# A change to a kernel

A Trainium2 kernel in raw Bass. Each change is traced through the code before it is run; then its result is given, and at the end why.

## The inputs

From the reference program:

~~~python
kernel_name = 'mk_gps_d2_gnn_r32_e562d3'
~~~

The reference program's inputs, by name, type and shape:

~~~text
x: float32 [625, 256]
src: int32 [20000]
dst: int32 [20000]
L0_gnn_W_l: float32 [256, 256]
L0_gnn_W_r: float32 [256, 256]
L0_gnn_att: float32 [4, 64]
L0_gnn_bias: float32 [256]
L0_gnn_gamma: float32 [256]
L0_gnn_beta: float32 [256]
L0_mix_ln1_g: float32 [256]
L0_mix_ln1_b: float32 [256]
L0_mix_Wx: float32 [256, 256]
L0_mix_bx: float32 [256]
L0_mix_Wq: float32 [32, 4]
L0_mix_Wk: float32 [32, 4]
L0_mix_Wv: float32 [32, 32]
L0_mix_Wo: float32 [256, 256]
L0_mix_bo: float32 [256]
L0_mix_ln2_g: float32 [256]
L0_mix_ln2_b: float32 [256]
L0_mix_W1: float32 [256, 1024]
L0_mix_b1: float32 [1024]
L0_mix_W2: float32 [1024, 256]
L0_mix_b2: float32 [256]
L0_ffn_gate_w: float32 [256, 16]
L0_ffn_gate_b: float32 [16]
L0_ffn_w1: float32 [16, 256, 512]
L0_ffn_w2: float32 [16, 256, 512]
L0_ffn_w3: float32 [16, 512, 256]
L1_gnn_Wq: float32 [256, 256]
L1_gnn_bq: float32 [256]
L1_gnn_Wk: float32 [256, 256]
L1_gnn_bk: float32 [256]
L1_gnn_Wv: float32 [256, 256]
L1_gnn_bv: float32 [256]
L1_gnn_Wskip: float32 [256, 256]
L1_gnn_bskip: float32 [256]
L1_gnn_Wgate: float32 [1, 768]
L1_gnn_bgate: float32 [1]
L1_gnn_ln_w: float32 [256]
L1_gnn_ln_b: float32 [256]
L1_gnn_prelu_a: float32 []
L1_mix_kln_weight: float32 [8, 1, 32]
L1_mix_kln_bias: float32 [8, 1, 32]
L1_mix_vln_weight: float32 [8, 1, 32]
L1_mix_vln_bias: float32 [8, 1, 32]
L1_ffn_ln1_w: float32 [256]
L1_ffn_ln2_w: float32 [256]
L1_ffn_wq: float32 [256, 256]
L1_ffn_wk: float32 [128, 256]
L1_ffn_wv: float32 [128, 256]
L1_ffn_wo: float32 [256, 256]
L1_ffn_router_w: float32 [8, 256]
L1_ffn_w1: float32 [8, 682, 256]
L1_ffn_w2: float32 [8, 256, 682]
L1_ffn_w3: float32 [8, 682, 256]
~~~

## The kernel

This version passes the check below. Parts that the changes do not touch are left out, as marked.

~~~python
from contextlib import ExitStack
import numpy as np
import concourse.bass as bass
from concourse import mybir
ALU = mybir.AluOpType
ACT = mybir.ActivationFunctionType
AX = mybir.AxisListType
F32 = mybir.dt.float32
BF16 = mybir.dt.bfloat16
FP16 = mybir.dt.float16
I32 = mybir.dt.int32
U32 = mybir.dt.uint32
N, D, E = 625, 256, 20000
P, T = 125, 5
K2 = D // 128
CHUNKS = [(0, 375, (0, 1, 2)), (375, 250, (3, 4))]
H = 4
HD = D // H
# ... lines 19 to 21 left out
NBLK = 8
DH = D // NBLK
# ... lines 24 to 29 left out
BANKS = 8
VW = 96
# ... lines 32 to 54 left out
SLOTS = 128
# ... lines 56 to 74 left out
class Chain:
    def __init__(self, eng, sem, base=0):
        self.eng, self.sem, self.base, self.n = eng, sem, base, 0
    def note(self, ins):
        self.n += 1
        return ins.then_inc(self.sem, 1)
    def fence(self):
        self.eng.wait_ge(self.sem, self.base + self.n)
    def link(self, ins):
        self.note(ins)
        self.fence()
ARENA = 18436
def build(nc, x_in, src_in, dst_in, vec0_in, vec1_in, fb_in, w0_in, w1_in, w2_in, mixw_in, exp0_in, exp0o_in,
          exp1_in, exp1o_in, exp1r_in, rope_in, out):
    ctx = ExitStack()
    with ctx:
        sems = {}
        def sem(name):
            if name not in sems:
                sems[name] = ctx.enter_context(nc.semaphore(name))
            return sems[name]
# ... lines 96 to 102 left out
        vec = sb("vec", [P, V_SIZE])
# ... lines 104 to 114 left out
        x, xn, ta, tb, tc, td, te = (sb(n, [P, T, D]) for n in ("x", "xn", "ta", "tb", "tc", "td", "te"))
        xlr = sb("xlr", [P, T, 2 * D])
        fa, fb_, fc, fd = (sb(n, [128, K2, N]) for n in ("fa", "fb", "fc", "fd"))
        kvbd = sb("kvbd", [NBLK * KR, D])
        ckv = sb("ckv", [128, K2, 128])
        stats, mv, rstd = sb("stats", [P, T, 6]), sb("mv", [P, T, 2]), sb("rstd", [P, T])
        hstat = sb("hstat", [P, 4, T * NBLK])
# ... lines 122 to 136 left out
        before = sb("before", [P, P], BF16)
# ... lines 138 to 144 left out
        gpart, gate = sb("gpart", [P, 3, T]), sb("gate", [P, T])
# ... lines 146 to 153 left out
        nmask = sb("nmask", [P, T, N], BF16)
# ... lines 155 to 192 left out
        banks = [ctx.enter_context(nc.psum_tensor(f"bank{b}", [128, 512], F32)) for b in range(BANKS)]
        full = [sem(f"full{b}") for b in range(BANKS)]
        free = [sem(f"free{b}") for b in range(BANKS)]
# ... lines 196 to 198 left out
        ticket = {}
        def V(layer, name):
            i = VECS[layer].index(name) * D
            return vec[:, i:i + D].unsqueeze(1).to_broadcast([P, T, D])
        def Vt(layer, name, width=D):
            i = VECS[layer].index(name) * D
            return vec[:, i:i + width]
# ... lines 206 to 208 left out
        def got(eng, name):
            b, n, _ = ticket[name if isinstance(name, tuple) else (name,)]
            eng.wait_ge(full[b], n)
            return banks[b], free[b]
        def read_out(eng, *key):
            last = {}
            for name, (b, _, n) in ticket.items():
                if name[:len(key)] == key:
                    last[b] = max(last.get(b, 0), n)
            assert last, key
            for b, n in last.items():
                eng.wait_ge(free[b], n)
# ... lines 221 to 224 left out
        all_tiles = lambda m: T
# ... lines 226 to 242 left out
        def _(pe):
            def group(name):
                b = ring["at"] % ring["n"]
                ring["at"] += 1
                return bank_for(name, b)
            def bank_for(name, b):
                if uses[b]:
                    pe.wait_ge(free[b], uses[b])
# ... lines 251 to 254 left out
            def all_free():
                for b in range(BANKS):
                    pe.wait_ge(free[b], uses[b])
            def to_fm(name, src):
                for k in range(K2):
                    for c, (off, w, tiles) in enumerate(CHUNKS):
                        bank, done = group((name, k, c))
                        for t in tiles:
                            mm = pe.transpose(bank[:, t * P - off:t * P - off + P],
                                              src[:, t, k * 128:(k + 1) * 128], ident[0:P, 0:P])
                        mm.then_inc(done, 1)
            def linear_tm(name, f, rhs, width, ks=K2):
                for t in range(T):
                    bank, done = group((name, t))
                    for k in range(ks):
                        mm = pe.matmul(bank[0:P, 0:width], f[:, k, t * P:(t + 1) * P], rhs(k),
                                       start=(k == 0), stop=(k == ks - 1))
                    mm.then_inc(done, 1)
            def linear_fm(name, f, weights, m_tiles, ks=K2):
                for m in range(m_tiles):
                    for c, (off, w, _) in enumerate(CHUNKS):
                        bank, done = group((name, m, c))
                        for k in range(ks):
                            mm = pe.matmul(bank[:, 0:w], W(weights, k)[:, m * 128:(m + 1) * 128],
                                           f[:, k, off:off + w], start=(k == 0), stop=(k == ks - 1))
                        mm.then_inc(done, 1)
# ... lines 281 to 293 left out
            for t in range(T):
                bank, done = group(("qv", t))
                for k in range(K2):
                    mm = pe.matmul(bank[0:P, k * 144:k * 144 + 144], fc[:, k, t * P:(t + 1) * P],
                                   mixw[:, :, :].rearrange("p a b -> p (a b)"), start=True, stop=True)
                mm.then_inc(done, 1)
            for c, (off, w, _) in enumerate(CHUNKS):
                bank, done = group(("kT", c))
                for k in range(K2):
                    mm = pe.matmul(bank[0:32, 0:w], mixk[:, k, :], fc[:, k, off:off + w],
                                   start=(k == 0), stop=(k == 1))
                mm.then_inc(done, 1)
            pe.wait_ge(sem("ksoft"), 1)
            bank, done = group("kN")
            for t in range(T):
                mm = pe.transpose(bank[0:P, t * 32:t * 32 + 32], fd[0:32, 0, t * P:(t + 1) * P], ident[0:32, 0:32])
            mm.then_inc(done, 1)
            pe.wait_ge(sem("qsoft"), 1)
            for c, (off, w, tiles) in enumerate(CHUNKS):
                bank, done = group(("qT", c))
                for t in tiles:
                    mm = pe.transpose(bank[0:32, t * P - off:t * P - off + P], te[:, t, 0:32], ident[0:P, 0:P])
                mm.then_inc(done, 1)
            read_out(pe, "kN")
            read_out(pe, "qv")
            bank, done = group("kv")
            for t in range(T):
                mm = pe.matmul(bank[0:32, 0:D], te[:, t, 32:64], td[:, t, :], start=(t == 0), stop=(t == T - 1))
            mm.then_inc(done, 1)
            read_out(pe, "kv")
            read_out(pe, "qT")
            for m in range(K2):
                for c, (off, w, _) in enumerate(CHUNKS):
                    bank, done = group(("qkv", m, c))
                    pe.matmul(bank[:, 0:w], kvbd[:, m * 128:(m + 1) * 128], fd[0:32, 1, off:off + w],
                              start=True, stop=True).then_inc(done, 1)
# ... lines 330 to 350 left out
            with pe.Fori(0, NG // 4) as i:
                for b in range(4):
                    s = b % 2
                    pe.wait_ge(sem("onehot"), i * 4 + (b + 1))
                    for j in range(G):
                        for m in range(T):
# ... lines 357 to 360 left out
                            mm = pe.matmul(rest, lhsT, oh[:, s, 0, j, 512:N], start=False, stop=False,
                                           skip_group_check=True)
                    mm.then_inc(sem("onehot_used"), 1)
            zeros(False).then_inc(sem("counted"), 1)
            pe.wait_ge(sem("counts_out"), 1)
            def attend(name, scores, v_rows, tiles_of):
                ring["n"] = 6
                def turn(i):
                    pe.wait_ge(sem(name + "_prob"), i + 1)
                    for c, off, w, tiles in chunks_upto(tiles_of(steps[i][0])):
                        bank, done = group((name, "pT", i, c))
                        for t in tiles:
                            mm = pe.transpose(bank[0:P, t * P - off:t * P - off + P],
                                              prob[:, i % 3, t * P:(t + 1) * P], ident[0:P, 0:P])
                        mm.then_inc(done, 1)
                def sum_v(i):
                    m, h = steps[i]
                    b = 6 + m % 2
                    if h == 0 and uses[b]:
                        pe.wait_ge(free[b], uses[b])
                    read_out(pe, name, "pT", i)
                    for t in range(tiles_of(m)):
                        mm = pe.matmul(banks[b][0:P, h * 128:h * 128 + VW], probT[:, i % 3, t * P:(t + 1) * P],
                                       v_rows(t, h), start=(t == 0), stop=(t == tiles_of(m) - 1))
                    mm.then_inc(sem(name + "_sum"), 1)
                    if h == H - 1:
                        uses[b] += 1
                        ticket[(name, "agg", m)] = (b, 0, uses[b])
                if scores:
                    scores(0, *steps[0])
                for i in range(len(steps) + 3):
                    if i + 1 < len(steps) and scores:
                        scores(i + 1, *steps[i + 1])
                    if 2 <= i < len(steps) + 2:
                        turn(i - 2)
                    if i >= 3:
                        sum_v(i - 3)
                ring["n"] = BANKS
            attend("l0", None, lambda t, h: xlr[:, t, h * HD:h * HD + VW], all_tiles)
            def experts(name, nblk, units, w_in, w_out, n_out):
                nu = len(units)
                def row_nodes(b, s):
                    pe.wait_ge(sem(name + "_sel"), b + 1)
                    after(pe, sem(name + "_ids"), b)
                    for q in range(2 * T):
                        mm = pe.matmul(banks[7][:, 0:2], sel[:, s, q, :], node_id[:, q % T, :], start=(q == 0),
                                       stop=(q == 2 * T - 1))
                    mm.then_inc(sem(name + "_nodes"), 1)
                def turn_rows(b, s):
                    pe.wait_ge(sem(f"{name}_xs{s}"), (b - s) * 8 + 16)
                    after(pe, sem(name + "_xsT"), b)
                    for k in range(K2):
                        mm = pe.transpose(banks[0][:, k * 128:(k + 1) * 128], xs[:, s, k * 128:(k + 1) * 128],
                                          ident[:, :])
                    mm.then_inc(sem(name + "_turned"), 1)
                def hidden(b, s):
                    pe.wait_ge(sem(f"{name}_in{s}"), (b - s) * 8 + 16)
                    pe.wait_ge(sem(name + "_xsT"), b + 1)
                    for j, tiles in enumerate(units):
                        buf = j if nu == 2 else s
                        after(pe, sem(name + "_mul"), b * nu + (j - 1))
                        for q in range(2):
                            for i, (m, rows) in enumerate(tiles):
                                for k in range(K2):
                                    mm = pe.matmul(banks[1 + 2 * q + buf][0:rows, i * SLOTS:(i + 1) * SLOTS],
                                                   w_in(s, q, k, m, rows), xsT[:, s, k, :],
                                                   start=(k == 0), stop=(k == 1))
                        mm.then_inc(sem(name + "_hid"), 1)
                def output(b, s):
# ... lines 430 to 433 left out
                    for m, rows in flat:
                        mm = pe.matmul(banks[5 + s][:, 0:D], hid[0:rows, s, m, :], w_out(s, m), start=(m == 0),
                                       stop=(m == len(flat) - 1))
                    mm.then_inc(sem(name + "_out"), 1)
# ... lines 438 to 451 left out
            def ranks(name, ne):
                pe.wait_ge(sem(name + "_picked"), 1)
                for what, m in (("rank", before), ("total", ones16)):
                    bank, done = group((name, what))
                    pe.matmul(bank[0:P, 0:T * NE0], m[:, :], pick16[:, :, :].rearrange("p t e -> p (t e)"),
                              start=True, stop=True).then_inc(done, 1)
            pe.wait_ge(sem("xn1"), T)
            to_fm("xnT1", xn)
            read_out(pe, "xnT1")
            linear_tm("gate0", fa, lambda k: W("gate0", k), NE0)
            ranks("e0", NE0)
            experts("e0", NBLK0, UNITS0,
                    lambda s, q, k, m, rows: exw[:, s, (q * 2 + k) * HID0 + m * HT0:(q * 2 + k) * HID0 + m * HT0 + rows],
                    lambda s, m: exo[:, s, m * D:(m + 1) * D], 1)
            pe.wait_ge(sem("xn2"), T)
            to_fm("xnT2", xn)
            read_out(pe, "xnT2")
            pe.wait_ge(sem("w1_in"), 16)
# ... lines 470 to 489 stand in the diff
            def l1_scores(i, m, h):
                k = h // 2
                for c, (off, w, _) in enumerate(CHUNKS):
                    bank, done = group(("l1", "s", i, c))
                    pe.matmul(bank[0:P, 0:w], fc[:, k, m * P:(m + 1) * P], fq[:, k, h % 2, off:off + w],
# ... lines 495 to 500 stand in the diff
            for name in ("aq", "aqr", "ak", "akr"):
                linear_fm(name, fa, name, K2)
            linear_tm("av", fa, lambda k: W("av", k), 128)
            pe.wait_ge(sem("roped"), 12)
            read_out(pe, "av")
            def l2_scores(i, m, h):
                g = h // 2
                for c, off, w, _ in chunks_upto(m + 1):
                    bank, done = group(("l2", "s", i, c))
                    pe.matmul(bank[0:P, 0:w], fq[:, g, h % 2, m * P:(m + 1) * P], fc[:, g, off:off + w],
                              start=True, stop=True).then_inc(done, 1)
            attend("l2", l2_scores, lambda t, h: td[:, t, (h // 2) * HD:(h // 2) * HD + VW], causal_tiles)
            read_out(pe, "l2", "agg")
            to_fm("yT", te)
            read_out(pe, "yT")
            linear_tm("ao", fa, lambda k: W("ao", k), D)
            pe.wait_ge(sem("flat"), 1)
            to_fm("flatT", ta)
            read_out(pe, "flatT")
            linear_tm("gate1", fa, lambda k: W("gate1", k), NE1)
# ... lines 521 to 525 left out
        def _(dve):
            own = Chain(dve, sem("dve_own"))
            v = nc.vector
            def inverse_root(dst, src, times, plus):
                n = dst.shape[1]
                val, bits, sq = root[:, 0, 0:n], root[:, 1, 0:n], root[:, 2, 0:n]
                own.link(v.tensor_scalar(val, src, times, plus, ALU.mult, ALU.add))
                own.link(v.tensor_scalar(bits.bitcast(I32), val.bitcast(I32), 1, None, ALU.logical_shift_right))
                own.link(v.tensor_scalar(dst.bitcast(I32), bits.bitcast(I32), -1.0, float(0x5F3759DF), ALU.mult,
                                         ALU.add))
                for _ in range(3):
                    own.link(v.tensor_tensor(sq, dst, dst, ALU.mult))
                    own.link(v.scalar_tensor_tensor(sq, sq, -0.5, val, ALU.mult, ALU.mult))
                    own.link(v.scalar_tensor_tensor(dst, sq, 1.5, dst, ALU.add, ALU.mult))
            def layernorm(src, dst, eps, done, stats_of=range(T)):
                for t in stats_of:
                    own.note(v.bn_stats(stats[:, t, :], src[:, t, :]))
                own.fence()
                for t in range(T):
                    own.note(v.bn_aggr(mv[:, t, :], stats[:, t, :]))
                own.fence()
                inverse_root(rstd[:, :], mv[:, :, 1], 1.0, eps)
                for t in range(T):
                    v.tensor_scalar(dst[:, t, :], src[:, t, :], mv[:, t, 0:1], rstd[:, t:t + 1], ALU.subtract,
                                    ALU.mult).then_inc(done[0], 1)
                dve.wait_ge(done[0], done[1])
            def affine(dst, layer, g, b, done):
                own.link(v.tensor_tensor(dst[:, :, :], dst[:, :, :], V(layer, g), ALU.mult))
                v.tensor_tensor(dst[:, :, :], dst[:, :, :], V(layer, b), ALU.add).then_inc(done, 1)
            def rmsnorm(src, dst, weight, junk, done):
                for t in range(T):
                    own.note(v.tensor_tensor_reduce(junk[:, t, :], src[:, t, :], src[:, t, :], 1.0 / D, 0.0, ALU.mult,
                                                    ALU.add, rsum[:, t:t + 1]))
                own.fence()
                inverse_root(rstd[:, :], rsum[:, :], 1.0, 1e-6)
                for t in range(T):
                    ins = v.scalar_tensor_tensor(dst[:, t, :], src[:, t, :], rstd[:, t:t + 1], Vt(1, weight), ALU.mult,
                                                 ALU.mult)
                ins.then_inc(done, 1)
            def from_fm(name, dst):
                for c, (off, w, _) in enumerate(CHUNKS):
                    bank, freed = got(dve, (name, 1, c))
                    v.tensor_copy(dst[:, 1, off:off + w], bank[:, 0:w]).then_inc(freed, 1)
# ... lines 569 to 572 left out
            def score_group(g, b, ch):
# ... lines 574 to 583 left out
                v.tensor_reduce(sc_ring[:, s, :, :].rearrange("p g h -> p (g h)"),
                                zl.rearrange("p (a c) -> p a c", c=HD), AX.X, ALU.add).then_inc(sem("scored"), 1)
# ... lines 586 to 604 left out
            layernorm(x, xn, 1e-5, (sem("xn0"), T))
# ... lines 606 to 614 left out
            for t in range(T):
                bank, freed = got(dve, ("lr", t))
                v.tensor_copy(xlr[:, t, :], bank[0:P, :]).then_inc(freed, 1)
            layernorm(xn, ta, 1e-5, (sem("ln1"), T))
            dve.wait_ge(sem("vec0_in"), 16)
            affine(ta, 0, "ln1_g", "ln1_b", sem("mixh"))
# ... lines 621 to 639 left out
            v.tensor_scalar(kstat[:, 1:2], kstat[:, 0:1], -1.0, None, ALU.mult).then_inc(sem("kmax"), 1)
            own.fence()
            q4 = te[:, :, 0:32].rearrange("p t (h r) -> p t h r", h=NBLK)
            qst = hstat[:, 0, :].rearrange("p (t h) -> p t h", t=T)
            qsu = hstat[:, 1, :].rearrange("p (t h) -> p t h", t=T)
            def spread(a):
                return a.unsqueeze(3).to_broadcast([P, T, NBLK, KR])
            own.link(v.tensor_reduce(qst, q4, AX.X, ALU.max))
            v.tensor_tensor(q4, q4, spread(qst), ALU.subtract).then_inc(sem("qshift"), 1)
            dve.wait_ge(sem("kexp"), 1)
            own.link(v.reciprocal(kstat[:, 0:1], kstat[:, 2:3]))
            v.tensor_scalar(fd[0:32, 0, :], fd[0:32, 0, :], kstat[:, 0:1], None, ALU.mult).then_inc(sem("ksoft"), 1)
            dve.wait_ge(sem("qexp"), 1)
            own.link(v.tensor_reduce(qst, q4, AX.X, ALU.add))
            own.link(v.reciprocal(qsu, qst))
            v.tensor_tensor(q4, q4, spread(qsu), ALU.mult).then_inc(sem("qsoft"), 1)
            score_early(1)
            bank, freed = got(dve, "kN")
            v.tensor_copy(te[:, :, 32:64], bank[0:P, 0:160].rearrange("p (t r) -> p t r", t=T))\
                .then_inc(freed, 1)
            for c, (off, w, _) in enumerate(CHUNKS):
                bank, freed = got(dve, ("qT", c))
                v.tensor_copy(fd[0:32, 1, off:off + w], bank[0:32, 0:w]).then_inc(freed, 1)
            bank, freed = got(dve, "kv")
            dve.wait_ge(sem("blocks"), 1)
            v.tensor_tensor(kvbd[:, :], bank[0:32, 0:D], block4[:, :], ALU.mult)\
                .then_inc(freed, 1)
            for c, (off, w, _) in enumerate(CHUNKS):
                bank, freed = got(dve, ("qkv", 1, c))
                v.tensor_copy(fb_[:, 1, off:off + w], bank[:, 0:w]).then_inc(freed, 1)
            for t in range(T):
                bank, freed = got(dve, ("attn", t))
                v.tensor_tensor(tb[:, t, :], bank[0:P, 0:D], tb[:, t, :], ALU.add).then_inc(freed, 1)
            read_out(dve, "attn")
            score_early(2)
            layernorm(tb, ta, 1e-5, (sem("ln2"), T))
            affine(ta, 0, "ln2_g", "ln2_b", sem("h2"))
            own.link(v.tensor_tensor(tb[:, :, :], tb[:, :, :], V(0, "b2"), ALU.add))
            from_fm("h2T", fb_)
            score_early(3, 4)
            for t in range(T):
                bank, freed = got(dve, ("m2", t))
                v.tensor_tensor(tb[:, t, :], bank[0:P, 0:D], tb[:, t, :], ALU.add).then_inc(freed, 1)
            read_out(dve, "m2")
# ... lines 684 to 688 left out
                        onehots(o + (b * per + c), c % 2)
            dve.wait_ge(sem("iotas"), 4)
            scores_and_onehots(EARLY, 4, 0, 2, early)
            with dve.Fori(0, PACED) as i:
                scores_and_onehots(i * 4 + (EARLY + 4), 4, i * 8 + 8, 2,
                                   Chain(dve, sem("edge_own"), i * (4 * EDGE_LINKS) + (EARLY + 4) * EDGE_LINKS))
            for z in range(EARLY + 4 + 4 * PACED, NG):
                score_group(z, z, Chain(dve, sem("edge_own"), z * EDGE_LINKS))
            REST = N - 512
            dve.wait_ge(sem("counted"), 1)
            dve.wait_ge(sem("zeros_out"), T * 16)
            for m in range(T):
                own.note(v.tensor_copy(cnt[:, m, 0:512], banks[m][0:P, :]))
            own.note(v.tensor_copy(cnt[:, 0:4, 512:N], banks[5][0:P, 0:4 * REST].rearrange("p (m n) -> p m n", m=4)))
            v.tensor_copy(cnt[:, 4, 512:N], banks[6][0:P, 0:REST]).then_inc(sem("counts_out"), 1)
# ... lines 704 to 710 stand in the diff
                        dve.wait_ge(sem(name + "_prob"), i - 2)
                    take_scores(i, m, h)
                    v.tensor_scalar(rneg[:, i:i + 1], rmx[:, i:i + 1], -1.0, None, ALU.mult)\
                        .then_inc(sem(name + "_max"), 1)
                def weights(i):
                    if not weigh:
                        return
                    m, h = steps[i]
                    dve.wait_ge(sem(name + "_exp"), i + 1)
                    if i >= 3:
                        read_out(dve, name, "pT", i - 3)
                    v.tensor_tensor_reduce(prob[:, i % 3, :], expd[:, i % 3, :], cnt[:, m, :], 1.0, 0.0, ALU.mult,
                                           ALU.add, rden[:, i:i + 1]).then_inc(sem(name + "_prob"), 1)
                def normalize(m):
                    cols = slice(m * H, (m + 1) * H)
                    dve.wait_ge(sem(name + "_prob"), (m + 1) * H)
                    own.link(guard(rrec[:, cols], rden[:, cols]))
                    own.link(v.reciprocal(rrec[:, cols], rrec[:, cols]))
                    dve.wait_ge(sem(name + "_sum"), (m + 1) * H)
                    b = 6 + m % 2
                    v.tensor_tensor(dst[:, m, :].rearrange("p (h c) -> p h c", h=H),
# ... lines 732 to 737 stand in the diff
                        maxima(i)
                    if i >= 2:
# ... lines 740 to 745 stand in the diff
                dve.wait_ge(sem(f"sdense{m % 2}"), 16 * (m // 2 + 1))
                v.tensor_tensor_reduce(masked[:, i % 3, :], sdense[:, m % 2, :, h], nmask[:, m, :], 1.0, -3e38,
                                       ALU.add, ALU.max, rmx[:, i:i + 1]).then_inc(sem("l0_taken"), 1)
                dve.wait_ge(sem("l0_taken"), i + 1)
            def from_banks(name, mask, scale, tiles_of):
                def take(i, m, h):
                    parts = chunks_upto(tiles_of(m))
                    for c, off, w, _ in parts:
                        bank, freed = got(dve, (name, "s", i, c))
                        v.tensor_tensor_reduce(
                            masked[:, i % 3, off:off + w], bank[0:P, 0:w], mask(m, off, w), scale, -3e38,
                            ALU.add, ALU.max, (rmx if c == 0 else rmx_a)[:, i:i + 1]).then_inc(freed, 1)
                    read_out(dve, name, "s", i)
                    if len(parts) == 2:
                        own.link(v.tensor_tensor(rmx[:, i:i + 1], rmx[:, i:i + 1], rmx_a[:, i:i + 1], ALU.max))
                return take
            attend("l0", l0_take, all_tiles, True,
                   lambda o, a: v.tensor_scalar(o, a, 1e-16, None, ALU.add), te)
            own.link(v.tensor_tensor(te[:, :, :], te[:, :, :], V(0, "g_bias"), ALU.add))
            v.tensor_scalar(tc[:, :, :], te[:, :, :], 0.0, None, ALU.min).then_inc(sem("elu_min"), 1)
            dve.wait_ge(sem("elu_exp"), 1)
            own.link(v.scalar_tensor_tensor(te[:, :, :], te[:, :, :], 0.0, tc[:, :, :], ALU.max, ALU.add))
            own.link(v.scalar_tensor_tensor(te[:, :, :], te[:, :, :], -1.0, xn[:, :, :], ALU.add, ALU.add))
            layernorm(te, ta, 1e-5, (sem("ln_g0"), T))
            affine(ta, 0, "g_gamma", "g_beta", sem("g0"))
            dve.wait_ge(sem("g0"), 1)
            own.link(v.tensor_tensor(x[:, :, :], x[:, :, :], ta[:, :, :], ALU.add))
            own.link(v.tensor_tensor(x[:, :, :], x[:, :, :], tb[:, :, :], ALU.add))
            def route(name, gate_name, ne, nblk, bias, eps):
                for t in range(T):
                    bank, freed = got(dve, (gate_name, t))
                    if bias is None:
                        ins = v.tensor_copy(lg[:, t, 0:ne], bank[0:P, 0:ne])
                    else:
                        ins = v.tensor_tensor(lg[:, t, 0:ne], bank[0:P, 0:ne], bias, ALU.add)
                    ins.then_inc(freed, 1)
                read_out(dve, gate_name)
                wide = lambda a: a[:, :].unsqueeze(2).to_broadcast([P, T, ne])
                own.link(v.tensor_reduce(rmax[:, :], lg[:, :, 0:ne], AX.X, ALU.max))
                v.tensor_tensor(lg[:, :, 0:ne], lg[:, :, 0:ne], wide(rmax), ALU.subtract)\
                    .then_inc(sem(gate_name + "_sh"), 1)
                dve.wait_ge(sem(gate_name + "_exp"), 1)
                own.link(v.tensor_reduce(rsum[:, :], pr[:, :, 0:ne], AX.X, ALU.add))
                own.link(v.reciprocal(rinv[:, :], rsum[:, :]))
                own.link(v.tensor_tensor(pr[:, :, 0:ne], pr[:, :, 0:ne], wide(rinv), ALU.mult))
                for t in range(T):
                    own.note(v.max(top8[:, t, :], pr[:, t, 0:ne]))
                own.fence()
                for t in range(T):
                    own.note(v.max_index(topi[:, t, :], top8[:, t, :], pr[:, t, 0:ne]))
                own.fence()
                own.link(v.tensor_copy(topf[:, :, :], topi[:, :, :]))
                for t in range(T):
                    for j in range(2):
                        own.note(v.tensor_scalar(pick[:, j, t, :], iota_e[:, :], topf[:, t, j:j + 1], None,
                                                 ALU.is_equal))
                own.fence()
# ... lines 803 to 832 left out
                own.link(v.tensor_tensor(rank[:, :, :], rank[:, :, :],
                                         first[:, :].unsqueeze(1).to_broadcast([P, T, NE0]), ALU.add))
                for j in range(2):
                    own.link(v.tensor_tensor(pick[:, j, :, :], pick[:, j, :, :], rank[:, :, :], ALU.mult))
                    own.link(v.tensor_reduce(slotf[:, j, :], pick[:, j, :, :], AX.X, ALU.add))
                own.note(v.tensor_copy(slot_rel[:, :], slotf[:, :, :].rearrange("p j t -> p (j t)")))
                v.tensor_copy(sloti[:, :, :], slotf[:, :, :]).then_inc(sem(name + "_slots"), 1)
                own.fence()
            def experts(name, nblk, units, then):
                nu = len(units)
                def select(b, s):
                    after(dve, sem(name + "_nodes"), b - 1)
                    after(dve, sem(name + "_shift"), b)
                    v.tensor_tensor(sel[:, s, :, :], iota_s[:, :].unsqueeze(1).to_broadcast([P, 2 * T, SLOTS]),
                                    slot_rel[:, :].unsqueeze(2).to_broadcast([P, 2 * T, SLOTS]), ALU.is_equal)\
                        .then_inc(sem(name + "_sel"), 1)
                    dve.wait_ge(sem(name + "_sel"), b + 1)
                    v.tensor_scalar(slot_rel[:, :], slot_rel[:, :], float(SLOTS), None, ALU.subtract)\
# ... lines 851 to 855 left out
                def step(b, s):
# ... lines 857 to 861 left out
                    for j, tiles in enumerate(units):
                        buf = j if nu == 2 else s
                        dve.wait_ge(sem(name + "_silu"), b * nu + (j + 1))
                        for i0, m0, n, rows in runs(tiles):
                            ins = v.tensor_tensor(hid[0:rows, s, m0:m0 + n, :],
                                                  banks[3 + buf][0:rows, i0 * SLOTS:(i0 + n) * SLOTS]
                                                  .rearrange("p (m n) -> p m n", n=SLOTS),
                                                  silu[0:rows, buf, i0:i0 + n, :], ALU.mult)
# ... lines 870 to 879 left out
                node_ids(0, 0)
                node_ids(1, 1)
                select(2, 0)
                block_steps(dve, nblk, step)
                copy_y(nblk - 1, (nblk - 1) % 2)
                for t in range(T):
                    dve.wait_ge(sem(f"{name}_back{t}"), 2 * 16)
                    for j in range(2):
                        v.scalar_tensor_tensor(x[:, t, :], yg[:, j, t, :], wtop[:, t, j:j + 1], x[:, t, :],
                                               ALU.mult, ALU.add).then_inc(sem(name + "_added"), 1)
                        dve.wait_ge(sem(name + "_added"), 2 * t + j + 1)
                    if then is not None:
                        then(t)
            layernorm(x, xn, 1e-5, (sem("xn1"), T))
            from_fm("xnT1", fa)
# ... lines 895 to 917 stand in the diff
                for rows, to in halves(1, off, w):
                    ins = v.tensor_scalar(to, bank[rows, 0:w], fbias[rows, FB_BQ + 1:FB_BQ + 2], None, ALU.add)
                ins.then_inc(freed, 1)
            for c, (off, w, _) in enumerate(CHUNKS):
                bank, freed = got(dve, ("gk", 1, c))
                v.tensor_scalar(fc[:, 1, off:off + w], bank[:, 0:w], fbias[:, FB_BK + 1:FB_BK + 2], None, ALU.add)\
                    .then_inc(freed, 1)
            for t in range(T):
# ... lines 926 to 948 stand in the diff
                                                ALU.add))
# ... lines 950 to 961 stand in the diff
            dve.wait_ge(sem("rope_in"), 16)
            for name, f in (("aq", fb_), ("ak", fc)):
                for m in range(K2):
                    for c, (off, w, _) in enumerate(CHUNKS):
                        bank, freed = got(dve, (name, m, c))
                        v.tensor_tensor(f[:, m, off:off + w], bank[:, 0:w], rope[:, 0, off:off + w],
                                        ALU.mult).then_inc(freed, 1)
                read_out(dve, name)
                for m in range(K2):
                    for c, (off, w, _) in enumerate(CHUNKS):
                        bank, freed = got(dve, (name + "r", m, c))
                        v.tensor_tensor(fd[:, m, off:off + w], bank[:, 0:w], rope[:, 1, off:off + w],
                                        ALU.mult).then_inc(freed, 1)
                        read_out(dve, name + "r", m, c)
                        for rows, to in (halves(m, off, w) if name == "aq" else [(slice(0, 128), f[:, m, off:off + w])]):
                            v.tensor_tensor(to, f[rows, m, off:off + w], fd[rows, m, off:off + w], ALU.add)\
                                .then_inc(sem("roped"), 1)
            for t in range(T):
                bank, freed = got(dve, ("av", t))
                v.tensor_copy(td[:, t, 0:128], bank[0:P, 0:128]).then_inc(freed, 1)
            attend("l2", from_banks("l2", lambda m, off, w: lower[:, (T - 1 - m) * P + off:(T - 1 - m) * P + off + w],
                                    HD ** -0.5, causal_tiles),
                   causal_tiles, False, lambda o, a: v.tensor_copy(o, a), te)
            from_fm("yT", fa)
            for t in range(T):
                bank, freed = got(dve, ("ao", t))
                v.tensor_tensor(tb[:, t, :], bank[0:P, 0:D], xn[:, t, :], ALU.add).then_inc(freed, 1)
            read_out(dve, "ao")
            rmsnorm(tb, ta, "rms2", td, sem("flat"))
            own.link(v.tensor_tensor(x[:, :, :], x[:, :, :], tb[:, :, :], ALU.add))
            from_fm("flatT", fa)
# ... lines 993 to 995 left out
        def _(act):
            a = nc.scalar
            def from_fm(name, dst):
                for c, (off, w, _) in enumerate(CHUNKS):
                    bank, freed = got(act, (name, 0, c))
                    a.activation(dst[:, 0, off:off + w], bank[:, 0:w], ACT.Copy).then_inc(freed, 1)
            def biased(name, f, bias, func=ACT.Identity, tiles=(0,)):
                for m in tiles:
                    for c, (off, w, _) in enumerate(CHUNKS):
                        bank, freed = got(act, (name, m, c))
                        a.activation(f[:, m, off:off + w], bank[:, 0:w], func, bias=fbias[:, bias + m:bias + m + 1])\
                            .then_inc(freed, 1)
            from_fm("xnT0", fa)
# ... lines 1009 to 1015 left out
            a.activation(te[:, :, 0:32], te[:, :, 0:32], ACT.Exp).then_inc(sem("qexp"), 1)
            for c, (off, w, _) in enumerate(CHUNKS):
                bank, freed = got(act, ("qkv", 0, c))
# ... lines 1019 to 1021 left out
            def attend(name, tiles_of, weigh):
                def exponentials(i):
                    w = tiles_of(steps[i][0]) * P
                    act.wait_ge(sem(name + "_max"), i + 1)
                    if weigh:
                        if i >= 3:
                            act.wait_ge(sem(name + "_prob"), i - 2)
                        a.activation(expd[:, i % 3, 0:w], masked[:, i % 3, 0:w], ACT.Exp, bias=rneg[:, i:i + 1])\
                            .then_inc(sem(name + "_exp"), 1)
                    else:
                        if i >= 3:
                            read_out(act, name, "pT", i - 3)
                        a.activation(prob[:, i % 3, 0:w], masked[:, i % 3, 0:w], ACT.Exp, bias=rneg[:, i:i + 1],
                                     accum_out=rden[:, i:i + 1]).then_inc(sem(name + "_prob"), 1)
                def turned_out(i):
                    if i >= 3:
                        act.wait_ge(sem(name + "_sum"), i - 2)
                    for c, off, w, _ in chunks_upto(tiles_of(steps[i][0])):
                        bank, freed = got(act, (name, "pT", i, c))
                        a.activation(probT[:, i % 3, off:off + w], bank[0:P, 0:w], ACT.Copy).then_inc(freed, 1)
                for i in range(len(steps) + 2):
                    if i < len(steps):
                        exponentials(i)
                    if i >= 2:
                        turned_out(i - 2)
# ... lines 1047 to 1092 left out
            attend("l1", all_tiles, True)
            act.wait_ge(sem("glogit"), 1)
# ... lines 1095 to 1103 left out
        def _(pool):
# ... lines 1105 to 1198 left out
            for q in range(2):
                p.memset(fq[(1 - q) * HD:(2 - q) * HD, :, q, :], 0.0).then_inc(sem("fq_zeros"), 1)
            choices("e1", row_tab[1], NBLK1)
        @block.sync
        def _(sp):
# ... lines 1204 to 1212 left out
            for q in range(4):
                rows = slice(32 * q, 32 * q + 32)
                sp.dma_start(mixw[rows, q, :], mixw_in[:, 0:KR + DH]).then_inc(sem("mixw_in"), 16)
                for k in range(K2):
                    at = (4 * k + q) * KR
                    sp.dma_start(mixk[rows, k, at:at + KR], mixw_in[:, KR + DH:]).then_inc(sem("mixw_in"), 16)
# ... lines 1219 to 1233 left out
            for m in range(T):
                if m >= 2:
                    sp.wait_ge(sem("l0_taken"), (m - 1) * H)
# ... lines 1237 to 1264 left out
            sp.dma_start(vec[:, 0:V_SIZE], vec1_in.partition_broadcast(P)).then_inc(sem("vec1_in"), 16)
# ... lines 1266 to 1275 left out
def kernel(**inputs):
# ... lines 1277 to 1287 left out
    l1 = [a["L1_gnn_bv"], a["L1_gnn_bskip"], a["L1_gnn_Wgate"], a["L1_gnn_ln_w"], a["L1_gnn_ln_b"],
# ... lines 1289 to 1338 left out
~~~

## The check

Each version is built for the chip and then run in the instruction-level simulator with its race detector on. The run must end, and the outputs must be finite and agree with the reference within bounds. A version can fail by a data race, a semaphore race, a deadlock, NaN or inf, wrong values, a read of memory that it has not written, or a refusal by the build. The simulator fills memory that was never written with NaN and refuses most reads of bytes that still belong to an earlier tile.

## Change 1, to the kernel above

~~~diff
--- before.py
+++ after.py
@@ -470,20 +470,6 @@
             linear_fm("gq", fa, "gq", K2)
             linear_fm("gk", fa, "gk", K2)
             linear_tm("gvs", fa, lambda k: W("gvs", k), 2 * D)
-            pe.wait_ge(sem("cmix"), 1)
-            for k in range(K2):
-                bank, done = group(("ckv", k))
-                for t in range(T):
-                    mm = pe.matmul(bank[:, 0:128], ta[:, t, k * 128:(k + 1) * 128], tb[:, t, k * 128:(k + 1) * 128],
-                                   start=(t == 0), stop=(t == T - 1))
-                mm.then_inc(done, 1)
-            read_out(pe, "ckv")
-            for t in range(T):
-                bank, done = group(("cout", t))
-                for k in range(K2):
-                    mm = pe.matmul(bank[0:P, k * 128:(k + 1) * 128], fa[:, k, t * P:(t + 1) * P], ckv[:, k, :],
-                                   start=True, stop=True)
-                mm.then_inc(done, 1)
             read_out(pe, "gq")
             read_out(pe, "gk")
             read_out(pe, "gvs")
@@ -495,6 +481,20 @@
                               start=True, stop=True).then_inc(done, 1)
             pe.wait_ge(sem("fq_zeros"), 2)
             attend("l1", l1_scores, lambda t, h: xlr[:, t, h * HD:h * HD + VW], all_tiles)
+            pe.wait_ge(sem("cmix"), 1)
+            for k in range(K2):
+                bank, done = group(("ckv", k))
+                for t in range(T):
+                    mm = pe.matmul(bank[:, 0:128], td[:, t, k * 128:(k + 1) * 128], tc[:, t, k * 128:(k + 1) * 128],
+                                   start=(t == 0), stop=(t == T - 1))
+                mm.then_inc(done, 1)
+            read_out(pe, "ckv")
+            for t in range(T):
+                bank, done = group(("cout", t))
+                for k in range(K2):
+                    mm = pe.matmul(bank[0:P, k * 128:(k + 1) * 128], fa[:, k, t * P:(t + 1) * P], ckv[:, k, :],
+                                   start=True, stop=True)
+                mm.then_inc(done, 1)
             pe.wait_ge(sem("ah"), 1)
             to_fm("ahT", ta)
             read_out(pe, "ahT")
@@ -704,7 +704,7 @@
             own.fence()
             dve.wait_ge(sem("counts_out"), 1)
             own.link(v.tensor_scalar(nmask[:, :, :], cnt[:, :, :], 0.0, -BIG, ALU.is_equal, ALU.mult))
-            def attend(name, take_scores, tiles_of, weigh, guard, dst):
+            def attend(name, take_scores, tiles_of, weigh, guard, dst, beside=None):
                 def maxima(i):
                     m, h = steps[i]
                     if not weigh and i >= 3:
@@ -732,6 +732,8 @@
                                     banks[b][0:P, :].rearrange("p (h c) -> p h c", h=H)[:, :, 0:HD],
                                     rrec[:, cols].unsqueeze(2).to_broadcast([P, H, HD]), ALU.mult)\
                         .then_inc(free[b], 1)
+                    if beside is not None:
+                        dve.wait_ge(free[b], ticket[(name, "agg", m)][2])
                 n = len(steps)
                 for i in range(n + 2):
                     if i < n:
@@ -740,6 +742,8 @@
                         weights(i - 2)
                     if i >= 7 and (i - 7) % H == 0:
                         normalize((i - 7) // H)
+                    if beside is not None:
+                        beside(i)
                 normalize(T - 1)
                 read_out(dve, name, "agg")
             def l0_take(i, m, h):
@@ -895,23 +899,6 @@
             route("e0", "gate0", NE0, NBLK0, vec[:, V_GATEB:V_GATEB + NE0], 0.0)
             experts("e0", NBLK0, UNITS0, lambda t: own.note(v.bn_stats(stats[:, t, :], x[:, t, :])))
             layernorm(x, xn, 1e-5, (sem("xn2"), T), stats_of=())
-            heads = lambda a: a[:, :, :].rearrange("p t (h c) -> p (t h) c", h=NBLK)
-            hb = lambda r: hstat[:, r, :].unsqueeze(2).to_broadcast([P, T * NBLK, DH])
-            own.link(v.tensor_reduce(hstat[:, 0, :], heads(xn), AX.X, ALU.add))
-            own.link(v.tensor_scalar(hstat[:, 0, :], hstat[:, 0, :], 1.0 / DH, None, ALU.mult))
-            own.link(v.tensor_tensor(heads(ta), heads(xn), hb(0), ALU.subtract))
-            own.link(v.tensor_tensor(tb[:, :, :], ta[:, :, :], ta[:, :, :], ALU.mult))
-            own.link(v.tensor_reduce(hstat[:, 1, :], heads(tb), AX.X, ALU.add))
-            inverse_root(hstat[:, 2, :], hstat[:, 1, :], 1.0 / (DH - 1), 0.0)
-            own.link(v.scalar_tensor_tensor(hstat[:, 1, :], hstat[:, 1, :], 1.0 / (DH - 1), hstat[:, 2, :], ALU.mult,
-                                            ALU.mult))
-            own.link(v.tensor_scalar(hstat[:, 1, :], hstat[:, 1, :], 1e-5, None, ALU.add))
-            own.link(v.reciprocal(hstat[:, 2, :], hstat[:, 1, :]))
-            own.link(v.tensor_tensor(heads(ta), heads(ta), hb(2), ALU.mult))
-            dve.wait_ge(sem("vec1_in"), 16)
-            own.link(v.tensor_tensor(tb[:, :, :], ta[:, :, :], V(1, "vln_w"), ALU.mult))
-            own.link(v.tensor_tensor(tb[:, :, :], tb[:, :, :], V(1, "vln_b"), ALU.add))
-            affine(ta, 1, "kln_w", "kln_b", sem("cmix"))
             from_fm("xnT2", fa)
             for c, (off, w, _) in enumerate(CHUNKS):
                 bank, freed = got(dve, ("gq", 1, c))
@@ -926,23 +913,56 @@
                 bank, freed = got(dve, ("gvs", t))
                 v.tensor_tensor(xlr[:, t, :], bank[0:P, :], Vt(1, "bv", 2 * D), ALU.add)\
                     .then_inc(freed, 1)
+            heads = lambda a: a[:, :, :].rearrange("p t (h c) -> p (t h) c", h=NBLK)
+            hb = lambda r: hstat[:, r, :].unsqueeze(2).to_broadcast([P, T * NBLK, DH])
+            def gate_parts(t):
+                skip = xlr[:, t, D:2 * D]
+                own.link(v.tensor_tensor(ta[:, t, :], skip, te[:, t, :], ALU.subtract))
+                for j, (a, w) in enumerate(((skip, "wg_skip"), (te[:, t, :], "wg_rst"), (ta[:, t, :], "wg_diff"))):
+                    own.note(v.tensor_tensor_reduce(tb[:, t, :], a, Vt(1, w), 1.0, 0.0, ALU.mult, ALU.add,
+                                                    gpart[:, j, t:t + 1]))
+                    own.fence()
+            def beside_l1(i):
+                if i == 0:
+                    own.link(v.tensor_reduce(hstat[:, 0, :], heads(xn), AX.X, ALU.add))
+                elif i == 1:
+                    own.link(v.tensor_scalar(hstat[:, 0, :], hstat[:, 0, :], 1.0 / DH, None, ALU.mult))
+                    own.link(v.tensor_tensor(heads(td), heads(xn), hb(0), ALU.subtract))
+                elif i == 2:
+                    own.link(v.tensor_tensor(tc[:, :, :], td[:, :, :], td[:, :, :], ALU.mult))
+                elif i == 3:
+                    own.link(v.tensor_reduce(hstat[:, 1, :], heads(tc), AX.X, ALU.add))
+                elif i == 4:
+                    inverse_root(hstat[:, 2, :], hstat[:, 1, :], 1.0 / (DH - 1), 0.0)
+                elif i == 5:
+                    own.link(v.scalar_tensor_tensor(hstat[:, 1, :], hstat[:, 1, :], 1.0 / (DH - 1), hstat[:, 2, :],
+                                                    ALU.mult, ALU.mult))
+                    own.link(v.tensor_scalar(hstat[:, 1, :], hstat[:, 1, :], 1e-5, None, ALU.add))
+                    own.link(v.reciprocal(hstat[:, 2, :], hstat[:, 1, :]))
+                elif i == 6:
+                    own.link(v.tensor_tensor(heads(td), heads(td), hb(2), ALU.mult))
+                elif i == 8:
+                    own.link(v.tensor_tensor(tc[:, :, :], td[:, :, :], V(1, "vln_w"), ALU.mult))
+                elif i == 10:
+                    own.link(v.tensor_tensor(tc[:, :, :], tc[:, :, :], V(1, "vln_b"), ALU.add))
+                elif i == 12:
+                    own.link(v.tensor_tensor(td[:, :, :], td[:, :, :], V(1, "kln_w"), ALU.mult))
+                elif i == 14:
+                    v.tensor_tensor(td[:, :, :], td[:, :, :], V(1, "kln_b"), ALU.add).then_inc(sem("cmix"), 1)
+                elif i == 16:
+                    own.link(v.tensor_tensor(x[:, :, :], x[:, :, :], xn[:, :, :], ALU.add))
+                elif i >= 9 and (i - 9) % H == 0:
+                    gate_parts((i - 9) // H)
+            dve.wait_ge(sem("vec1_in"), 16)
+            attend("l1", from_banks("l1", lambda m, off, w: nmask[:, m, off:off + w], HD ** -0.5, all_tiles),
+                   all_tiles, True, lambda o, a: v.tensor_scalar(o, a, 1e-30, None, ALU.max), te, beside_l1)
+            gate_parts(T - 1)
+            own.link(v.tensor_tensor(gate[:, :], gpart[:, 0, :], gpart[:, 1, :], ALU.add))
+            v.tensor_tensor(gate[:, :], gate[:, :], gpart[:, 2, :], ALU.add).then_inc(sem("glogit"), 1)
             for k in range(K2):
                 bank, freed = got(dve, ("ckv", k))
                 v.scalar_tensor_tensor(ckv[:, k, :], bank[:, 0:128], 1.0 / N, block32[:, :], ALU.mult, ALU.mult)\
                     .then_inc(freed, 1)
-            for t in range(T):
-                bank, freed = got(dve, ("cout", t))
-                v.tensor_tensor(tc[:, t, :], bank[0:P, 0:D], xn[:, t, :], ALU.add).then_inc(freed, 1)
-            attend("l1", from_banks("l1", lambda m, off, w: nmask[:, m, off:off + w], HD ** -0.5, all_tiles),
-                   all_tiles, True, lambda o, a: v.tensor_scalar(o, a, 1e-30, None, ALU.max), te)
-            own.link(v.tensor_tensor(ta[:, :, :], xlr[:, :, D:2 * D], te[:, :, :], ALU.subtract))
-            for j, (a, w) in enumerate(((xlr[:, :, D:2 * D], "wg_skip"), (te, "wg_rst"), (ta, "wg_diff"))):
-                for t in range(T):
-                    own.note(v.tensor_tensor_reduce(tb[:, t, :], a[:, t, :], Vt(1, w), 1.0, 0.0, ALU.mult, ALU.add,
-                                                    gpart[:, j, t:t + 1]))
-                own.fence()
-            own.link(v.tensor_tensor(gate[:, :], gpart[:, 0, :], gpart[:, 1, :], ALU.add))
-            v.tensor_tensor(gate[:, :], gate[:, :], gpart[:, 2, :], ALU.add).then_inc(sem("glogit"), 1)
             dve.wait_ge(sem("gated"), 1)
             for t in range(T):
                 own.note(v.scalar_tensor_tensor(te[:, t, :], ta[:, t, :], gate[:, t:t + 1], te[:, t, :], ALU.mult,
@@ -950,12 +970,14 @@
             own.fence()
             layernorm(te, ta, 1e-5, (sem("ln_g1"), T))
             affine(ta, 1, "ln_w", "ln_b", sem("g1"))
+            for t in range(T):
+                bank, freed = got(dve, ("cout", t))
+                v.tensor_tensor(x[:, t, :], bank[0:P, 0:D], x[:, t, :], ALU.add).then_inc(freed, 1)
             dve.wait_ge(sem("g1"), 1)
             own.link(v.tensor_scalar(te[:, :, :], ta[:, :, :], 0.0, vec[:, V_PRELU:V_PRELU + 1], ALU.min, ALU.mult))
             own.link(v.scalar_tensor_tensor(ta[:, :, :], ta[:, :, :], 0.0, te[:, :, :], ALU.max, ALU.add))
+            read_out(dve, "cout")
             own.link(v.tensor_tensor(x[:, :, :], x[:, :, :], ta[:, :, :], ALU.add))
-            read_out(dve, "cout")
-            own.link(v.tensor_tensor(x[:, :, :], x[:, :, :], tc[:, :, :], ALU.add))
             layernorm(x, xn, 1e-5, (sem("xn3"), T))
             rmsnorm(xn, ta, "rms1", tb, sem("ah"))
             from_fm("ahT", fa)
~~~

### Trace

1. Hunks in order.
- PE: the `ckv` and `cout` groups and their `cmix` wait move from before the l1 score setup to after `attend("l1", ...)`. The `ckv` operands become `td` and `tc` instead of `ta` and `tb`.
- DVE `attend`: a new argument `beside`, a wait on `free[b]` after each normalize, and a call `beside(i)` on each trip.
- DVE, after `layernorm(x, xn, ... "xn2")`: the head-norm block is removed, including `dve.wait_ge(sem("vec1_in"), 16)`.
- DVE, after the `gvs` loop: `gate_parts`, `beside_l1`, a `vec1_in` wait, attend l1, the gate sums and the `ckv` copies.
- DVE tail: `cout` is added into `x` after the g1 affine; the `tc` add goes away.

2. Bank ring. Attend runs with `ring["n"] = 6` and banks 6 and 7 for sums, then restores `BANKS`. Do the later `ckv` groups take a bank still being read? `bank_for` waits `free[b]` to `uses[b]`. For banks 6 and 7 attend adds one to `uses[b]` per m, and normalize gives one `free[b]` each: m = 0, 2, 4 on bank 6, and m = 1, 3 on bank 7. The counts match, so a `ckv` or `cout` group on bank 6 starts only after normalize(4).

3. New wait `dve.wait_ge(free[b], ticket[(name, "agg", m)][2])`. The PE body stands before the DVE body and fills `ticket` there. The value is `uses[b]` after that m. The awaited increment is on the normalize just issued, on the same queue, so the wait cannot be circular. For m = 0 the next increment of `free[6]` is m = 2, which comes later on that queue, so no other increment can meet this wait.

4. Loop trips of `beside_l1`. There are T * H = 20 steps, so i runs 0 to 21. Normalize happens at i = 7, 11, 15 and 19 for m = 0 to 3. `gate_parts` matches i = 9, 13, 17 and 21, giving t = 0 to 3. The explicit cases are 0 to 6, 8, 10, 12, 14 and 16, so none hides a gate trip. `te[:, 0, :]` is written at i = 7 and waited for before use at i = 9; t = 3 is written at 19 and used at 21. t = 4 follows `normalize(T - 1)` and its wait. Each of the three reductions into `tb[:, t, :]` is fenced before the next one reuses it.

5. Values of the head norm. i = 0 and 1 give the mean and `td = xn - mean`; i = 2 and 3 square into `tc` and sum; i = 4 and 5 form the divisor; i = 6 scales `td`. At i = 8 `tc = td * vln_w`, at 10 `tc` gets `vln_b`, at 12 `td` is scaled by `kln_w`, at 14 `td` gets `kln_b` with `cmix`. Formerly `tb` was v and `ta` was k, with `ta` stationary in `ckv`; now `td` is stationary and `tc` moving, the same roles. Every step but the last is linked, and the last carries `cmix`, on which PE waits. The `tc` writes are complete before that instruction issues.

6. Lifetimes. `cout` reads `fa` as xnT2. The next writer of `fa` is `from_fm("ahT", fa)`, whose banks PE fills after `cout`; the Trainium skill states that matmuls complete in program order, so that holds. `td` is next written by the `av` copies, which wait on later PE groups. In the printed lines l1 reads `xlr`, `fc` and `fq`, and neither `tc` nor `td`.

7. Residual. At i = 16 `x += xn`, linked. After `affine`, `x[:, t, :]` gets each `cout` bank, and `read_out(dve, "cout")` stands before `x += ta`. The old sum was x + ta + (cout + xn); the new one has the same terms. A deadlock between PE and DVE? PE waits `cmix` after attend, and DVE issues it at i = 14 within attend, needing no `ckv`. The `ckv` reads come after attend on both sides, and `cout` waits only on those. `gated` depends on `glogit`, issued before the `ckv` copies. No cycle appears.

8. The removed wait. Before, `dve.wait_ge(sem("vec1_in"), 16)` stood ahead of `from_fm("xnT2", fa)` and so ahead of everything after it on DVE. Which reads of layer 1 vectors now precede the moved wait? DVE order is now: `from_fm("xnT2", fa)`; the `gq` copies with `fbias`; the `gk` copies with `fbias`; then for each t
`v.tensor_tensor(xlr[:, t, :], bank[0:P, :], Vt(1, "bv", 2 * D), ALU.add)`;
then the definitions; then `dve.wait_ge(sem("vec1_in"), 16)`.
`Vt(1, ...)` returns `vec[:, i:i + width]`, 2 * D = 512 columns. So all five `gvs` trips read `vec` before the wait.

9. Who writes those bytes? `sp.dma_start(vec[:, 0:V_SIZE], vec1_in.partition_broadcast(P)).then_inc(sem("vec1_in"), 16)` overwrites the whole of `vec`, which held layer 0 vectors used up to `V(0, "g_beta")`. Could another chain order its landing before the `gvs` add? The `gvs` wait is `full[b]` from PE. PE before that waited on `xn2`, the xnT2 read-out and `w1_in`, a separate semaphore. The Trainium skill's DMA page says that transfers are not ordered with one another and that only the full completion count means the data has landed. Hence `w1_in` reaching 16 says nothing about the `vec` transfer.

10. Other possible links. `got(dve, ("gq", 1, c))` and `gk` are again PE groups. The ACT and SP lines that could wait on `vec1_in` are left out; none of the printed ones does. `route("e0", ...)` reads `vec[:, V_GATEB:...]` earlier, with no layer 1 wait printed. The remaining layer 1 reads (`wg_*`, `vln_*` and `kln_*` among them) follow the moved wait and are safe.

11. Does the value go wrong? The transfer is placed among SP's layer 0 tail, and the experts run long before `gvs`, so the bytes have probably landed and the numbers probably agree. The read is still ordered by nothing: DVE reads `vec` while a DMA write to it has no completed wait on that path. A detector of unordered accesses finds the pair on any timing.

12. Weighing. Banks, trip counts, values and the residual sum all close. The one fault is the `vec1_in` wait that left with the head-norm block and came back after the `gvs` loop, leaving `Vt(1, "bv", 2 * D)` unordered against the DMA into `vec`. The forecast is a data race on `vec`, met at the first `gvs` add, unless an unprinted wait elsewhere supplies the order.

Verdict before the run: it fails with a data race (chance of passing: 10 in 100).

### Result

The version failed with a data race.

~~~text
RaceCondition: Single-core race (core 0)
READ(vec) without proper synchronization with prior op WRITE(vec) that updates vec1_in to 16, but this READ only waited on vec1_in >= 0. The prior op is SDMA packets on HWDGE queue of SP (qSPDynamicHW) engines 0,1,2,3,4 (#84 on engine 0).
Prior Instruction I-7631 :  SP DMACopy out=[dt.float32@vec_set:[[3330, 125], [1, 3330]]] in=[dt.float32@in_vec1_set:[[0, 125], [1, 3330]]] queue=qSPDynamicHW mode=Copy oob_is_err=True cce_op=AluOpType.bypass single_packet=False ant_dge_precooked=True  update:S[vec1_in]+=16
Current Instruction I-4551 : DVE TensorTensor wait:S[full5]>=18 out=[dt.float32@xlr_set:[[2560, 125], [1, 512]]] in=[dt.float32@bank5_set:[[512, 125], [1, 512]], dt.float32@vec_set:[[3330, 125], [1, 512]]] op=AluOpType.add  update:S[free5]++1
  Fil
~~~

## Trying a fix

Steps 8 and 9 found it: I-4551, the `gvs` add from bank 5, waits `full5` >= 18 and has `vec1_in` >= 0 behind it, against I-7631 on SP's queue. The wait must precede that loop; later printed layer 1 reads stay covered. The message is cut at "Fil".

~~~diff
--- before.py
+++ after.py
@@ -910,4 +910,5 @@
                 v.tensor_scalar(fc[:, 1, off:off + w], bank[:, 0:w], fbias[:, FB_BK + 1:FB_BK + 2], None, ALU.add)\
                     .then_inc(freed, 1)
+            dve.wait_ge(sem("vec1_in"), 16)
             for t in range(T):
                 bank, freed = got(dve, ("gvs", t))
@@ -954,5 +955,4 @@
                 elif i >= 9 and (i - 9) % H == 0:
                     gate_parts((i - 9) // H)
-            dve.wait_ge(sem("vec1_in"), 16)
             attend("l1", from_banks("l1", lambda m, off, w: nmask[:, m, off:off + w], HD ** -0.5, all_tiles),
                    all_tiles, True, lambda o, a: v.tensor_scalar(o, a, 1e-30, None, ALU.max), te, beside_l1)
~~~

The full count of 16 now stands on DVE ahead of the first `Vt(1, "bv", 2 * D)`, and every later layer 1 read on DVE inherits it. The wait stood even earlier before the change, so a new circular wait is unlikely. No count or allocation changes. The remaining risk is a second fault in the moved `td`, `tc` or bank traffic that the first one hid; the trace's arguments on those hold on the printed lines. Chance of passing: 86 in 100.

The patched version passed the check.

The run confirms that no second fault shows in the simulator once `vec1_in` is waited for before the `gvs` loop; the patched version was not run on a chip. The patch cures the fault and keeps the whole change; on DVE only the `gvs` adds lose their freedom to start early. The wait could also stand before `from_fm("xnT2", fa)`, which would hold more copies back. No run tested the deletion of the later wait alone.

## Why change 1 failed

The deciding rule is on the DMA page of the Trainium skill: only the full completion count shows that the data has landed. Before the change, the wait deleted with the head-norm block supplied that count ahead of all the printed layer 1 reads on DVE. A chip has no other printed order here, so it could add layer 0 or partly replaced values as `bv`; whether timing would hide that is not run.

The trace in hindsight. Steps 8 and 9 decided it. One clause of step 9 stops short: the earlier contents of `vec` are used past `V(0, "g_beta")`, since `route("e0", ...)` reads `vec[:, V_GATEB:V_GATEB + NE0]` after it, as step 10 notes; the verdict does not rest on that clause. Steps 9 and 10 rested partly on left-out ACT and SP lines; the message settles that no unprinted wait ordered the read. Step 11's guess that the bytes have probably landed stays not run.

To carry over. When a removed or moved block contains a DMA wait, list every later access that needs the buffer as the DMA fills it, on that engine or on one that it orders, and check that each is still ordered after the full count, by the wait in its new place or by another.
